# Per-trip completion counting for the overflow-edge gathers on the Pool queue

A Trainium2 kernel in raw Bass, reviewed for correctness before it was run.

## The reference

~~~python
import numpy as np
import jax
import jax.numpy as jnp
def _softmax(x, axis=-1):
    return jax.nn.softmax(x, axis=axis)
def _gelu(x):
    return jax.nn.gelu(x, approximate=True)
def _silu(x):
    return jax.nn.silu(x)
def _sigmoid(x):
    return jax.nn.sigmoid(x)
def _layernorm(x, axis=-1, eps=1e-05):
    m = jnp.mean(x, axis=axis, keepdims=True)
    v = jnp.var(x, axis=axis, keepdims=True)
    return (x - m) / jnp.sqrt(v + eps)
def _scatter_add(tgt, idx, src, axis=0):
    return tgt.at[idx].add(src)
def _segment_sum(src, seg, n):
    return jax.ops.segment_sum(src, seg, n)
kernel_name = 'mk_gnn_preln_d1_gnn_r16_8da1f6'
def setup_inputs(seed: int=0):
    np.random.seed(seed)
    _w = jnp.asarray
    def _rec_inputs():
        import jax
        import jax.numpy as jnp
        _gk = jax.random.key(seed)
        x = -0.000202 + 1 * jax.random.normal(jax.random.fold_in(_gk, 1), (6250, 64), jnp.float32)
        _s = jax.random.randint(jax.random.fold_in(_gk, 2), (100000,), 0, 6250, jnp.int32)
        _d = jax.random.randint(jax.random.fold_in(_gk, 3), (100000,), 0, 6250, jnp.int32)
        _loop = jnp.arange(6250, dtype=jnp.int32)
        src = jnp.concatenate([_s, _d, _loop])
        dst = jnp.concatenate([_d, _s, _loop])
        _o = jnp.argsort(dst, stable=True)
        src = src[_o]
        dst = dst[_o]
        edge_attr_64 = -5.16925e-05 + 1.00005 * jax.random.normal(jax.random.fold_in(_gk, 11), (206250, 64), jnp.float32)
        return (x, src, dst, edge_attr_64)
    x, src, dst, edge_attr_64 = _rec_inputs()
    def _L0_gnn_setup():
        import jax, jax.numpy as jnp
        import numpy as np
        N = 6250
        E = 100000
        C = 64
        H = 64
        L = 4
        EPS_MSG = 1e-07
        LN_EPS = 1e-05
        def _layernorm(x, g, b):
            mu = jnp.mean(x, axis=-1, keepdims=True)
            var = jnp.mean(jnp.square(x - mu), axis=-1, keepdims=True)
            return (x - mu) * jax.lax.rsqrt(var + LN_EPS) * g + b
        def _genconv(h, edge_attr, src, dst, w1, b1, g1, bb1, w2, b2, t):
            msg = jax.nn.relu(h[src] + edge_attr) + EPS_MSG
            m = msg * t
            seg_max = jax.lax.stop_gradient(jax.ops.segment_max(m, dst, num_segments=N))
            ex = jnp.exp(m - seg_max[dst])
            denom = jax.ops.segment_sum(ex, dst, num_segments=N)
            alpha = ex / (denom[dst] + 1e-16)
            agg = jax.ops.segment_sum(msg * alpha, dst, num_segments=N)
            out = h + agg
            z = jax.nn.relu(_layernorm(out @ w1 + b1, g1, bb1))
            return z @ w2 + b2
        key = jax.random.key(seed)
        ks = jax.random.split(key, 16)
        s = 0.05
        return {'x': jax.random.normal(ks[0], (N, C), jnp.float32), 'edge_index': jax.random.randint(ks[1], (2, E), 0, N, jnp.int32), 'edge_attr': jax.random.normal(ks[2], (E, C), jnp.float32), 'enc_node_w': jax.random.normal(ks[3], (C, H), jnp.float32) * s, 'enc_node_b': jnp.zeros((H,), jnp.float32), 'enc_edge_w': jax.random.normal(ks[4], (C, H), jnp.float32) * s, 'enc_edge_b': jnp.zeros((H,), jnp.float32), 'ln_g': jnp.ones((L, H), jnp.float32), 'ln_b': jnp.zeros((L, H), jnp.float32), 'mlp1_w': jax.random.normal(ks[5], (L, H, 2 * H), jnp.float32) * s, 'mlp1_b': jnp.zeros((L, 2 * H), jnp.float32), 'mlp_ln_g': jnp.ones((L, 2 * H), jnp.float32), 'mlp_ln_b': jnp.zeros((L, 2 * H), jnp.float32), 'mlp2_w': jax.random.normal(ks[6], (L, 2 * H, H), jnp.float32) * s, 'mlp2_b': jnp.zeros((L, H), jnp.float32), 't': jnp.ones((L,), jnp.float32)}
    _L0_gnn_all = _L0_gnn_setup()
    _L0_gnn_in = {k: v for k, v in _L0_gnn_all.items() if k in ('enc_node_w', 'enc_node_b', 'enc_edge_w', 'enc_edge_b', 'ln_g', 'ln_b', 'mlp1_w', 'mlp1_b', 'mlp_ln_g', 'mlp_ln_b', 'mlp2_w', 'mlp2_b', 't')}
    del _L0_gnn_all
    return {'x': x, 'src': src, 'dst': dst, 'edge_attr_64': edge_attr_64, 'L0_gnn_enc_node_w': _L0_gnn_in['enc_node_w'], 'L0_gnn_enc_node_b': _L0_gnn_in['enc_node_b'], 'L0_gnn_enc_edge_w': _L0_gnn_in['enc_edge_w'], 'L0_gnn_enc_edge_b': _L0_gnn_in['enc_edge_b'], 'L0_gnn_ln_g': _L0_gnn_in['ln_g'], 'L0_gnn_ln_b': _L0_gnn_in['ln_b'], 'L0_gnn_mlp1_w': _L0_gnn_in['mlp1_w'], 'L0_gnn_mlp1_b': _L0_gnn_in['mlp1_b'], 'L0_gnn_mlp_ln_g': _L0_gnn_in['mlp_ln_g'], 'L0_gnn_mlp_ln_b': _L0_gnn_in['mlp_ln_b'], 'L0_gnn_mlp2_w': _L0_gnn_in['mlp2_w'], 'L0_gnn_mlp2_b': _L0_gnn_in['mlp2_b'], 'L0_gnn_t': _L0_gnn_in['t']}
def reference(x, src, dst, edge_attr_64, L0_gnn_enc_node_w, L0_gnn_enc_node_b, L0_gnn_enc_edge_w, L0_gnn_enc_edge_b, L0_gnn_ln_g, L0_gnn_ln_b, L0_gnn_mlp1_w, L0_gnn_mlp1_b, L0_gnn_mlp_ln_g, L0_gnn_mlp_ln_b, L0_gnn_mlp2_w, L0_gnn_mlp2_b, L0_gnn_t):
    import jax
    import jax.numpy as jnp
    def _L0_gnn_ref(x, edge_index, edge_attr, enc_node_w, enc_node_b, enc_edge_w, enc_edge_b, ln_g, ln_b, mlp1_w, mlp1_b, mlp_ln_g, mlp_ln_b, mlp2_w, mlp2_b, t):
        import jax, jax.numpy as jnp
        import numpy as np
        N = 6250
        E = 100000
        C = 64
        H = 64
        L = 4
        EPS_MSG = 1e-07
        LN_EPS = 1e-05
        def _layernorm(x, g, b):
            mu = jnp.mean(x, axis=-1, keepdims=True)
            var = jnp.mean(jnp.square(x - mu), axis=-1, keepdims=True)
            return (x - mu) * jax.lax.rsqrt(var + LN_EPS) * g + b
        def _genconv(h, edge_attr, src, dst, w1, b1, g1, bb1, w2, b2, t):
            msg = jax.nn.relu(h[src] + edge_attr) + EPS_MSG
            m = msg * t
            seg_max = jax.lax.stop_gradient(jax.ops.segment_max(m, dst, num_segments=N))
            ex = jnp.exp(m - seg_max[dst])
            denom = jax.ops.segment_sum(ex, dst, num_segments=N)
            alpha = ex / (denom[dst] + 1e-16)
            agg = jax.ops.segment_sum(msg * alpha, dst, num_segments=N)
            out = h + agg
            z = jax.nn.relu(_layernorm(out @ w1 + b1, g1, bb1))
            return z @ w2 + b2
        src, dst = (edge_index[0], edge_index[1])
        h = x @ enc_node_w + enc_node_b
        e = edge_attr @ enc_edge_w + enc_edge_b
        h = _genconv(h, e, src, dst, mlp1_w[0], mlp1_b[0], mlp_ln_g[0], mlp_ln_b[0], mlp2_w[0], mlp2_b[0], t[0])
        for i in range(1, L):
            z = jax.nn.relu(_layernorm(h, ln_g[i], ln_b[i]))
            h = h + _genconv(z, e, src, dst, mlp1_w[i], mlp1_b[i], mlp_ln_g[i], mlp_ln_b[i], mlp2_w[i], mlp2_b[i], t[i])
        return jax.nn.relu(_layernorm(h, ln_g[0], ln_b[0]))
    edge_index = jnp.stack([src, dst])
    h = jnp.maximum(_layernorm(x, axis=-1), 0.0)
    x = x + _L0_gnn_ref(h, edge_index, edge_attr_64, L0_gnn_enc_node_w, L0_gnn_enc_node_b, L0_gnn_enc_edge_w, L0_gnn_enc_edge_b, L0_gnn_ln_g, L0_gnn_ln_b, L0_gnn_mlp1_w, L0_gnn_mlp1_b, L0_gnn_mlp_ln_g, L0_gnn_mlp_ln_b, L0_gnn_mlp2_w, L0_gnn_mlp2_b, L0_gnn_t)
    return x
_drawn_inputs = setup_inputs
def setup_inputs(seed=0):
    import zlib
    import numpy as np
    out = dict(_drawn_inputs(seed))
    spreads = {'L0_gnn_enc_node_b': (0.0, 0.1),
     'L0_gnn_enc_edge_b': (0.0, 0.1),
     'L0_gnn_ln_g': (1.0, 0.2),
     'L0_gnn_ln_b': (0.0, 0.1),
     'L0_gnn_mlp1_b': (0.0, 0.1),
     'L0_gnn_mlp_ln_g': (1.0, 0.2),
     'L0_gnn_mlp_ln_b': (0.0, 0.1),
     'L0_gnn_mlp2_b': (0.0, 0.1),
     'L0_gnn_t': (1.0, 0.2)}
    factors = {}
    for name, (base, spread) in spreads.items():
        noise = np.random.default_rng([zlib.crc32(name.encode()), seed]).standard_normal(out[name].shape)
        drawn = base * np.exp(spread * noise) if base else spread * noise
        out[name] = jnp.asarray(drawn.astype(out[name].dtype))
    for name, factor in factors.items():
        out[name] = (out[name] * factor).astype(out[name].dtype)
    return out
~~~

## The kernel before

This version passed the check below.

Parts that the change does not touch are left out, as marked.

~~~python
from contextlib import ExitStack
import numpy as np
import concourse.bass as bass
from concourse import mybir
ACT = mybir.ActivationFunctionType
ALU = mybir.AluOpType
AX = mybir.AxisListType
F32 = mybir.dt.float32
BF16 = mybir.dt.bfloat16
I32 = mybir.dt.int32
N, E, C, L = 6250, 206250, 64, 4
TN = 50
NT = 49
NPAD = 128 * TN
NCH = 1612
W = 132
EPS = 1e-5
NEG = -1e30
LOW = -1e29
class Tok:
    def __init__(self, sem, val):
        self.sem, self.val = sem, val
class Queue:
# ... lines 24 to 27 left out
    def op(self, eng, fn, *waits):
        self.n[eng] += 1
        t = Tok(self.sems[eng], self.n[eng])
        self.q[eng].append((fn, waits, t.sem, 1))
        return t
    def dma(self, eng, fn, sem, total, *waits):
        self.q[eng].append((fn, waits, sem, 16))
        return Tok(sem, total)
    def emit(self, eng, e):
        for fn, waits, sem, inc in self.q[eng]:
# ... lines 38 to 45 left out
class Chain:
    def __init__(self, e, sem, base):
        self.e, self.sem, self.base, self.n = e, sem, base, 0
    def do(self, ins):
        self.n += 1
        ins.then_inc(self.sem, 1)
        return self.n
    def wait(self, n=None):
        self.e.wait_ge(self.sem, self.base + (self.n if n is None else n))
def build(nc, a, out):
    ctx = ExitStack()
    sb = lambda name, shape, dt=F32: ctx.enter_context(nc.sbuf_tensor("sb_" + name, shape, dt))
    ps = lambda name, shape: ctx.enter_context(nc.psum_tensor(name, shape, F32))
    sem = lambda name: ctx.enter_context(nc.semaphore(name))
    dram = lambda name, shape, dt=F32: nc.dram_tensor(name, shape, dt, kind="Internal").ap()
# ... lines 61 to 90 left out
    EBA = sb("EB", [128, 8192])
    GBA = sb("GB", [128, 8192])
    EB = [EBA[:, 4096 * i:4096 * (i + 1)] for i in range(2)]
    GB = [GBA[:, 4096 * i:4096 * (i + 1)] for i in range(2)]
    AB = sb("AB", [128, 4096])
# ... lines 96 to 102 left out
    RM = sb("RM", [128, C])
# ... lines 104 to 112 left out
    SIX = sb("SIX", [128, 8], I32)
    SA, SAT, SG, SV, SM = (sb(n, [128, 512]) for n in ("SA", "SAT", "SG", "SV", "SM"))
# ... lines 115 to 118 left out
    nw = sb("nw", [128, 10])
    heads = sb("heads", [128, NCH], I32)
    junk = [sb(f"junk{i}", [128, NCH], BF16) for i in range(2)]
    cnt, off0, fine, rp = (sb(n, [128, 52]) for n in ("cnt", "off0", "fine", "rp"))
    offi = sb("offi", [128, 52], I32)
    cl0, cls, rnk = (sb(n, [128, TN]) for n in ("cl0", "cls", "rnk"))
    rnki = sb("rnki", [128, TN], I32)
    RUN = [sb(f"RUN{i}", [128, 128]) for i in range(2)]
    sct = [sb(f"sct{i}", [128, 128]) for i in range(2)]
    st6 = sb("st6", [128, TN * 6])
    sm = sb("sm", [128, TN * 10])
    oh = sb("oh", [128, TN * 128], BF16)
    jm = sb("jm", [TN, 1])
    jr = sb("jr", [1, TN * 4])
    jri = sb("jri", [1, TN * 4], I32)
    xn = GBA[:, 0:TN * C]
    tb = GBA[:, 4096:4096 + TN * C]
    dblk = EBA[:, 0:51 * 128].bitcast(I32)
    pdn = [ps(f"pden{i}", [128, 512]) for i in range(2)]
    pnm = [ps(f"pnum{i}", [128, 512]) for i in range(2)]
    psT = ps("psT", [128, 512])
    psE = ps("psE", [128, 512])
    psF = ps("psF", [128, 512])
    ENG = ("pool", "dve", "act", "pe", "sp")
    eng_sem = {k: sem("q_" + k) for k in ENG}
    Q = Queue(eng_sem)
    s_c, s_hd, s_x, s_w, s_tab, s_inv, s_rk = (sem(n) for n in ("s_c", "s_hd", "s_x", "s_w", "s_tab", "s_inv", "s_rk"))
    s_db = [sem(f"s_db{i}") for i in range(4)]
    s_g = [[sem(f"s_g{i}_{q}") for q in range(8)] for i in range(2)]
    s_e = [[sem(f"s_e{i}_{q}") for q in range(8)] for i in range(2)]
    s_at = sem("s_at")
    s_ix0 = [sem(f"s_ix0{i}") for i in range(2)]
    s_ix1 = [sem(f"s_ix1{i}") for i in range(2)]
    s_ixs = [sem(f"s_ixs{i}") for i in range(2)]
    s_sc = [sem(f"s_sc{i}") for i in range(2)]
    (s_add, s_rel, s_stt, s_max, s_rm, s_sub, s_exp, s_mul, s_pq, s_tr, s_ta, s_em, s_ee, s_rpb, s_msk, s_go) = (
        sem(n) for n in ("s_add", "s_rel", "s_stt", "s_max", "s_rm", "s_sub", "s_exp", "s_mul", "s_pq",
                         "s_tr", "s_ta", "s_em", "s_ee", "s_rpb", "s_msk", "s_go"))
    s_own, s_self, s_jt, s_fl = (sem(n) for n in ("s_own", "s_self", "s_jt", "s_fl"))
    (w_d, w_off, w_ix, w_at, w_g, w_tr, w_ta, w_em, w_sub, w_ex) = (
        sem(n) for n in ("w_d", "w_off", "w_ix", "w_at", "w_g", "w_tr", "w_ta", "w_em", "w_sub", "w_ex"))
    (f_d, f_o, f_ot, f_os, f_y, f_v, f_r, f_l, f_yn, f_yt, f_u, f_h, f_z, f_b) = (
        sem(n) for n in ("f_d", "f_o", "f_ot", "f_os", "f_y", "f_v", "f_r", "f_l", "f_yn", "f_yt", "f_u", "f_h", "f_z", "f_b"))
    def ld(eng, o, i, s, total, *w):
        return Q.dma(eng, lambda e: e.dma_start(o, i), s, total, *w)
    k_cst = ld("sp", cst[:, :], a["cst"], s_c, 16)
    k_hd = ld("sp", heads[:, :], a["heads"].to_broadcast([128, NCH]), s_hd, 16)
    z0 = Q.op("pool", lambda e: e.memset(rk[96:128, :], 0.0))
    z1 = Q.op("dve", lambda e: e.memset(webd[:, :], 0.0))
    z2 = Q.op("dve", lambda e: e.memset(wnbd[:, :], 0.0))
    z3 = Q.op("dve", lambda e: e.memset(ob[:, C:], 1.0))
    z4 = Q.op("dve", lambda e: e.memset(one1[:, :], 1.0))
    z5 = Q.op("dve", lambda e: e.memset(epst[:, :], EPS))
    Q.op("dve", lambda e: e.memset(GBA[:, 3200:4096], 0.0))
    Q.op("dve", lambda e: e.memset(GBA[:, 7296:8192], 0.0))
    rk3 = rk[:, :].rearrange("p (t w) -> p t w", w=W)
    k_x = ld("act", rk3[0:125, :, 68:132], a["x"].rearrange("(p t) c -> p t c", t=TN), s_x, 16, z0)
    loads = [(webd[0:64, 0:64], a["we"]), (webd[64:128, 64:128], a["we"]),
             (wnbd[0:64, 0:64], a["wn"]), (wnbd[64:128, 64:128], a["wn"]),
             (w1a[0:64, :].rearrange("c (l k) -> c l k", l=L), a["w1"].rearrange("l c k -> c l k")),
             (w1a[64:65, :], a["b1"].rearrange("l k -> (l k)").unsqueeze(0)),
             (w2s[:, :].rearrange("k (l c) -> k l c", l=L), a["w2"].rearrange("l k c -> k l c")),
             (b2r[:, :], a["b2"].rearrange("l c -> (l c)").unsqueeze(0)),
             (g8[0:L, :], a["g1"]),
             (g8[L:2 * L, :], a["bb1"]),
             (lnr[:, 0:L * C], a["lng"].rearrange("l c -> (l c)").unsqueeze(0).to_broadcast([128, L * C])),
             (lnr[:, L * C:], a["lnb"].rearrange("l c -> (l c)").unsqueeze(0).to_broadcast([128, L * C])),
             (tcol[:, :], a["t"].unsqueeze(0).to_broadcast([128, L])),
             (bnr[:, 0:C], a["bn"].unsqueeze(0).to_broadcast([128, C])),
             (bnr[:, C:], a["be"].unsqueeze(0).to_broadcast([128, C])),
             (jmin[:, :], a["jmin"])]
    for o, i in loads:
        k_w = ld("act", o, i, s_w, 16 * len(loads), z1, z2)
    for o, i in ((trib, tri), (onesb, ones), (iotab, iota)):
        k_b = Q.op("dve", lambda e, o=o, i=i: e.tensor_copy(o[:, :], i), k_cst)
    kc = [k_cst, k_hd]
    for t in range(51):
        kc.append(Q.op("dve", lambda e, t=t: e.tensor_scalar(junk[t % 2][:, :], heads[:, :], ncol[:, t:t + 1], 0.0, ALU.is_lt, ALU.add,
                                                             accum_out=cnt[:, t:t + 1]), k_hd, kc[t]))
    k = Q.op("dve", lambda e: e.tensor_scalar(off0[:, 0:51], cnt[:, 0:51], -1.0, 0.0, ALU.add, ALU.max), kc[-1])
# ... lines 199 to 201 left out
    for i, ts in enumerate(grp):
        for t in ts:
            k_d = Q.dma("pool", lambda e, t=t: e.indirect_dma_start(
                dblk[:, 128 * t:128 * (t + 1)], None, a["dst"], bass.IndirectOffsetOnAxis(offi[:, t:t + 1], 0)),
                *((s_db[i], 16 * (len(ts) - (2 if i == 0 else 0))) if t > 1 else (s_sc[t], 16)), k_off)
            k_db.append(k_d)
    k_db = [k_db[t] if t < 2 else k_db[ts[-1]] for ts in grp for t in ts]
# ... lines 209 to 304 left out
    V = (25, 24)
    qs = lambda b, q: b[:, 512 * (7 - q):512 * (8 - q)]
    q3 = lambda b, q: qs(b, q).rearrange("p (j c) -> p j c", c=C)
    at = lambda buf, T, base, n, w: buf[:, bass.ds(T * w + base, n)]
    def tiles(e, body, tail):
        for l in range(L):
            body(l, 0, 0, l * V[0], False)
            with e.Fori(0, (NT - 1) // 2) as i:
                body(l, 1, i * 2 + 1, i + l * V[1], True)
                body(l, 0, i * 2 + 2, i + (l * V[0] + 1), True)
            tail(l)
    class Code:
        def __init__(self, e):
            self.e, self.cur, self.nxt, self.old = e, e.alloc_register("cur"), e.alloc_register("nxt"), e.alloc_register("old")
            e.reg_mov(self.cur, 0)
            e.reg_load(self.nxt, jt[0][0:1, 0:1])
        def first(self):
            self.e.wait_ge(s_jt, 1)
            self.e.reg_load(self.nxt, jt[1][0:1, 0:1])
        def take(self):
            self.e.reg_mov(self.old, self.e.snap(self.cur))
            self.e.reg_mov(self.cur, self.e.snap(self.nxt))
            self.v = self.e.snap(self.cur)
            return self.v & 127
        def ahead(self, l, T):
            self.e.reg_load(self.nxt, jt[min(l, 1)][0:1, bass.ds(T + 1, 1)])
            return self.e.snap(self.nxt) & 127
        def own(self):
            return (self.v >> 7) & 1
        def more(self):
            return self.v >> 8
        def last_more(self):
            return self.e.snap(self.old) >> 8
    def steps(e, cd, reg, body):
        with e.If(cd.more() > 0):
            with e.Fori(0, cd.more()):
                n = e.snap(reg)
                body(n)
                e.reg_add(reg, n, 1)
    def pool(e):
        Q.emit("pool", e)
        for w in ready:
            e.wait_ge(w.sem, w.val)
        cd = Code(e)
        qa, qb = e.alloc_register("qa"), e.alloc_register("qb")
        wn = e.alloc_register("wn")
        for r in (qa, qb, wn):
            e.reg_mov(r, 0)
        def wait(*pairs):
            for s, v in pairs:
                e.wait_ge(s, v)
            e.sem_inc(s_go, 1)
        def fetch(par, T, vis, J):
            e.tensor_copy(rpb[par][:, :], at(rpa, T, 0, 3, 3)).then_inc(s_rpb, 1)
            wait((s_rpb, T + 1))
            with e.If(J > 0):
                e.indirect_dma_start(ixb[par][:, :], None, a["src"], bass.IndirectOffsetOnAxis(rpb[par][:, 0:1], 0)).then_inc(s_ix0[par], 16)
                e.indirect_dma_start(AB[:, 2048:4096], None, a["attr"], bass.IndirectOffsetOnAxis(rpb[par][:, 1:2], 0)).then_inc(s_at, 16)
                with e.If(J > 32):
                    e.indirect_dma_start(AB[:, 0:2048], None, a["attr"], bass.IndirectOffsetOnAxis(rpb[par][:, 2:3], 0)).then_inc(s_at, 16)
                with e.Else():
                    e.inc_swdge_sem([s_at], [16])
        def scatter(l, par):
            e.indirect_dma_start(tab[(l + 1) % 2] if l < L - 1 else out, bass.IndirectOffsetOnAxis(idb[par][:, 0:1], 0),
                                 zs[par][:, :], None).then_inc(s_sc[par], 16)
        def body(l, par, T, vis, prev):
            J = cd.take()
            if l == 0 and not prev:
                fetch(0, 0, 0, J)
            if l > 0 and not prev:
                for i in range(2):
                    e.wait_ge(s_sc[i], 16 * V[i] * l + 16)
            wait((s_pq, e.snap(qb if prev else qa) * 2 + 1),
                 (s_ix0[par], vis * 16 + 16) if l == 0 else (s_ix1[par], (vis - V[par]) * 16 + 16))
            def g(j):
                p = 63 - j
                e.indirect_dma_start(GB[par][:, C * p:C * (p + 1)], None, tab[l % 2],
                                     bass.IndirectOffsetOnAxis(ixb[par][:, p:p + 1], 0)).then_inc(s_g[par][j // 8], 16)
            def part(j, end):
                if j < end:
# ... lines 385 to 387 left out
                    with e.Else():
                        e.inc_swdge_sem([s_g[par][j // 8]], [16 * (end - j)])
            def quarters(q, end):
                if q < end:
                    with e.If(J > 8 * q):
                        with e.If(J > 8 * q + 7):
                            for j in range(8 * q, 8 * q + 8):
                                g(j)
                        with e.Else():
                            part(8 * q, 8 * q + 8)
                        quarters(q + 1, end)
                    with e.Else():
                        e.inc_swdge_sem(s_g[par][q:end], [128] * (end - q))
            if l == 0:
                quarters(0, 1)
            else:
                with e.If(cd.own() > 0):
                    e.inc_swdge_sem([s_g[par][0]], [16])
                with e.Else():
                    g(0)
                with e.If(J > 7):
                    for j in range(1, 8):
                        g(j)
                with e.Else():
                    part(1, 8)
            Jn = cd.ahead(l, T)
            if l == 0:
                w = [(s_tr, (e.snap(qa) + ((J + 7) >> 3)) * 4)]
                if prev:
                    w += [(s_add, e.snap(qa)), (s_ixs[1 - par], (vis + par) * 16)]
                wait(*w)
                fetch(1 - par, T + 1, vis + par, Jn)
            quarters(1, 2)
            if prev:
                with e.If(T > 1):
                    wait((f_z, T + (l * NT - 1)))
                    scatter(l, par)
            quarters(2, 8)
            def more(n):
                wait((w_off, n + 1))
                e.indirect_dma_start(SIX[:, :], None, a["src"], bass.IndirectOffsetOnAxis(sidx[:, 0:1], 0)).then_inc(w_ix, 16)
                e.indirect_dma_start(SA[:, :], None, a["attr"], bass.IndirectOffsetOnAxis(sidx[:, 1:2], 0)).then_inc(w_at, 16)
                wait((w_ix, n * 16 + 16))
                for j in range(8):
                    e.indirect_dma_start(SG[:, C * j:C * (j + 1)], None, tab[l % 2],
                                         bass.IndirectOffsetOnAxis(SIX[:, j:j + 1], 0)).then_inc(w_g, 16)
            steps(e, cd, wn, more)
            e.reg_mov(qb, e.snap(qa))
            e.reg_add(qa, e.snap(qa), (J + 7) >> 3)
        def tail(l):
            for par in (1, 0):
                e.wait_ge(f_z, (l + 1) * NT - par)
                scatter(l, par)
            cd.first()
        tiles(e, body, tail)
        for i in range(2):
            e.wait_ge(s_sc[i], 16 * V[i] * L + 16)
    def dve(e):
        Q.emit("dve", e)
        for w in ready:
            e.wait_ge(w.sem, w.val)
        cd = Code(e)
        qr, wn, wd = (e.alloc_register(n) for n in ("qr", "wn", "wd"))
        for r in (qr, wn, wd):
            e.reg_mov(r, 0)
        KD = [21] * (L - 1) + [20]
        chain = {}
        def newton(ch, o):
            e.wait_ge(f_r, ch.r)
            ch.do(e.scalar_tensor_tensor(out=nw[:, o + 2:o + 3], in0=mv[:, 1:2], scalar=EPS, in1=nw[:, o + 1:o + 2], op0=ALU.add, op1=ALU.mult))
            ch.wait()
            ch.do(e.scalar_tensor_tensor(out=nw[:, o + 3:o + 4], in0=nw[:, o + 2:o + 3], scalar=-0.5, in1=nw[:, o + 1:o + 2], op0=ALU.mult, op1=ALU.mult))
            ch.wait()
            ch.do(e.scalar_tensor_tensor(out=nw[:, o:o + 1], in0=nw[:, o + 3:o + 4], scalar=1.5, in1=nw[:, o + 1:o + 2], op0=ALU.add, op1=ALU.mult))
            ch.wait()
        def sums(l, par, T, qend):
            ch = Chain(e, f_d, T * KD[l] + l * NT * KD[0])
            e.wait_ge(s_pq, qend * 2 + 1)
            view = lambda p: p[:, :].rearrange("p (s c) -> p c s", c=C)
            ch.do(e.tensor_reduce(den[:, :], view(pdn[par]), AX.X, ALU.add))
            ch.do(e.tensor_reduce(num[:, :], view(pnm[par]), AX.X, ALU.add))
        def beyond(l, par, T, qend):
            v = lambda b: b[:, :].rearrange("p (j c) -> p j c", c=C)
            vc = lambda b: b[:, :].rearrange("p (j c) -> p c j", c=C)
            def more(n):
                ch = Chain(e, w_d, e.snap(wd))
                ch.wait()
                ch.do(e.tensor_scalar(soff[:, :], soff[:, :], -8.0, None, ALU.add))
                ch.do(e.tensor_scalar(smd[:, :], smd[:, :], 8.0, None, ALU.add))
                ch.wait()
                ch.do(e.tensor_scalar(sidx[:, 0:1], soff[:, :], 0.0, None, ALU.max))
                e.tensor_scalar(sidx[:, 1:2], soff[:, :], 0.0, 64.0, ALU.max, ALU.mult).then_inc(w_off, 1)
                ch.do(e.tensor_scalar(smk[:, :], iota[:, 0:8], smd[:, 0:1], NEG, ALU.is_lt, ALU.mult))
                e.wait_ge(w_em, n * 4 + 4)
                e.wait_ge(w_g, n * 128 + 128)
                ch.do(e.tensor_tensor(SV[:, :], SG[:, :], pnm[1 - par][:, :], ALU.add))
                ch.wait()
                ch.do(e.tensor_scalar(SV[:, :], SV[:, :], 0.0, None, ALU.max))
                ch.wait()
                ch.do(e.scalar_tensor_tensor(out=v(SM), in0=v(SV), scalar=tcol[:, l:l + 1],
                                             in1=smk[:, :].unsqueeze(2).to_broadcast([128, 8, C]), op0=ALU.mult, op1=ALU.add))
                ch.wait()
                ch.do(e.tensor_reduce(sqm[:, :], vc(SM), AX.X, ALU.max))
                ch.wait()
                ch.do(e.tensor_tensor(smx[:, :], RM[:, :], sqm[:, :], ALU.max))
                ch.wait()
                ch.do(e.tensor_tensor(sdl[:, :], RM[:, :], smx[:, :], ALU.subtract))
                e.tensor_tensor(v(SM), v(SM), smx[:, :].unsqueeze(1).to_broadcast([128, 8, C]), ALU.subtract).then_inc(w_sub, 1)
                e.wait_ge(w_ex, n + 1)
                ch.do(e.tensor_tensor(den[:, :], den[:, :], sdl[:, :], ALU.mult))
                ch.do(e.tensor_tensor(num[:, :], num[:, :], sdl[:, :], ALU.mult))
                ch.do(e.tensor_tensor(SV[:, :], SV[:, :], SM[:, :], ALU.mult))
                ch.do(e.tensor_reduce(ssd[:, :], vc(SM), AX.X, ALU.add))
                ch.do(e.tensor_copy(RM[:, :], smx[:, :]))
                ch.wait()
                ch.do(e.tensor_tensor(den[:, :], den[:, :], ssd[:, :], ALU.add))
                ch.do(e.tensor_reduce(ssn[:, :], vc(SV), AX.X, ALU.add))
                ch.wait()
                ch.do(e.tensor_tensor(num[:, :], num[:, :], ssn[:, :], ALU.add))
                e.reg_add(wd, ch.base, ch.n)
            with e.If(cd.more() > 0):
                base = e.snap(wd)
                sums(l, par, T, qend)
                e.wait_ge(f_d, (T * KD[l] + l * NT * KD[0]) + 2)
                e.tensor_scalar(soff[:, :], at(rk, T, 2, 1, W), 0.0, None, ALU.add).then_inc(w_d, 1)
                e.tensor_scalar(smd[:, :], at(rk, T, 3, 1, W), 0.0, None, ALU.add).then_inc(w_d, 1)
                e.reg_add(wd, base, 2)
            steps(e, cd, wn, more)
            with e.If(cd.more() > 0):
                base = e.snap(wd)
                e.wait_ge(w_d, base)
                e.memset(smk[:, :], 0.0).then_inc(w_d, 1)
                e.reg_add(wd, base, 1)
        def stage(k, l, par, F, vis):
            g = F + l * NT
            if k == 0:
# ... lines 524 to 533 left out
                e.tensor_tensor(ob[:, 0:C], ag[:, :], at(rk, F, 4, C, W), ALU.add).then_inc(f_o, 1)
                return
            ch = chain[0]
            if k == 1:
                e.wait_ge(f_y, g + 1)
                ch.do(e.bn_stats(bst[:, :], psF[:, 128:256]))
                e.wait_ge(s_sc[par], vis * 16 + 16)
                ch.wait()
                ch.do(e.tensor_scalar(idb[par][:, :], at(rk, F, 1, 1, W), 0.0, None, ALU.add))
# ... lines 543 to 559 left out
            else:
# ... lines 561 to 575 left out
                assert ch.n == KD[l], ch.n
        def body(l, par, T, vis, prev):
            nq = (cd.take() + 7) >> 3
            qb = e.snap(qr)
            e.tensor_scalar(mask[:, :], iota[:, 0:C], at(rk, T, 3, 1, W), NEG, ALU.is_lt, ALU.mult).then_inc(s_msk, 1)
            if l == 0:
                e.wait_ge(s_ix0[par], vis * 16 + 16)
                e.tensor_tensor(eq[:, :], ixb[par][:, 63:64], at(rk, T, 1, 1, W), ALU.is_equal).then_inc(s_own, 1)
                e.wait_ge(s_own, T * 2 + 1)
                e.scalar_tensor_tensor(out=at(own, T, 0, 1, 1), in0=at(rk, T, 0, 1, W), scalar=0.0, in1=eq[:, :],
                                       op0=ALU.is_equal, op1=ALU.max).then_inc(s_own, 1)
            else:
                with e.If(cd.own() > 0):
                    e.tensor_tensor(GB[par][:, 63 * C:64 * C], at(rk, T, 4, C, W), bnr[:, C:2 * C], ALU.add).then_inc(s_self, 1)
                with e.Else():
                    e.sem_inc(s_self, 1)
            def add(q):
                if l and q == 0:
                    e.wait_ge(s_self, T + ((l - 1) * NT + 1))
                e.wait_ge(s_g[par][q], vis * 128 + 128)
                e.wait_ge(s_e[par][q], vis * 16 + 16)
                e.tensor_tensor(qs(EB[par], q), qs(EB[par], q), qs(GB[par], q), ALU.add).then_inc(s_add, 1)
            def logits(q):
# ... lines 599 to 610 left out
                else:
                    e.wait_ge(s_rm, qb + q)
                    e.tensor_tensor(RM[:, :], RM[:, :], m, ALU.max).then_inc(s_rm, 1)
            def sub(q):
                if q == 0:
                    e.wait_ge(s_rm, qb + nq)
                e.tensor_tensor(q3(GB[par], q), q3(GB[par], q), RM[:, :].unsqueeze(1).to_broadcast([128, 8, C]),
                                ALU.subtract).then_inc(s_sub, 1)
            def weigh(q):
                e.wait_ge(s_exp, qb + (q + 1))
                e.tensor_tensor(qs(EB[par], q), qs(EB[par], q), qs(GB[par], q), ALU.mult).then_inc(s_mul, 1)
            upd = lambda k: stage(k, l, 1 - par, T - 1, prev_vis(l, par, vis)) if prev else None
            add(0)
            with e.If(nq > 1):
                add(1)
            logits(0)
            if prev:
                with e.If(cd.last_more() < 1):
                    sums(l, 1 - par, T - 1, qb)
# ... lines 630 to 635 left out
            cd.ahead(l, T)
            with e.If(nq > 3):
                add(3)
            with e.If(nq > 2):
                logits(2)
            upd(2)
            with e.If(nq > 4):
                add(4)
            with e.If(nq > 3):
                logits(3)
            upd(3)
            upd(4)
            def first(q):
                if q == 8:
                    return logits(7)
                with e.If(nq > q):
                    add(q)
                    logits(q - 1)
                    first(q + 1)
                with e.Else():
                    if q > 5:
                        logits(q - 1)
                    else:
                        with e.If(nq > 4):
                            logits(4)
            def second(q):
                if q == 8:
                    return weigh(7)
                with e.If(nq > q):
                    sub(q)
                    weigh(q - 1)
                    second(q + 1)
                with e.Else():
                    weigh(q - 1)
            first(5)
            sub(0)
            second(1)
            beyond(l, par, T, qb + nq)
            e.reg_add(qr, qb, nq)
        def prev_vis(l, par, vis):
            if par == 1:
                return vis + (l * V[0] - l * V[1])
            return vis + (l * V[1] - l * V[0] - 1)
        def tail(l):
            with e.If(cd.more() < 1):
                sums(l, 0, NT - 1, e.snap(qr))
            if l == 0:
                e.wait_ge(s_fl, 1)
                e.tensor_reduce(owm[:, :], psT[0:TN, 0:128], AX.X, ALU.min).then_inc(s_own, 1)
                e.wait_ge(s_fl, 2)
                e.scalar_tensor_tensor(out=jt[1][:, :], in0=psE[0:1, 0:TN], scalar=128.0, in1=jt[0][:, :], op0=ALU.mult, op1=ALU.add).then_inc(s_jt, 1)
            for k in range(5):
                stage(k, l, 0, NT - 1, l * V[0] + V[0] - 1)
            cd.first()
        tiles(e, body, tail)
    def act(e):
        e.preload_act_table_set("natural_log_exp_and_others")
        Q.emit("act", e)
        for w in ready:
            e.wait_ge(w.sem, w.val)
        cd = Code(e)
        qr, wn = e.alloc_register("qr"), e.alloc_register("wn")
        e.reg_mov(qr, 0)
        e.reg_mov(wn, 0)
        def up(base, q):
            e.wait_ge(s_tr, (base + (q + 1)) * 4)
            if q > 1:
                e.wait_ge(s_em, (base + (q - 1)) * 4)
            e.activation(ATs[q % 2][:, :], psT[:, :], ACT.Copy).then_inc(s_ta, 1)
        def down(par, base, q, qb):
            if q == 0 and qb is not None:
                e.wait_ge(s_pq, qb * 2 + 1)
            e.wait_ge(s_em, (base + (q + 1)) * 4)
            e.activation(qs(EB[par], q), psE[:, :], ACT.Copy).then_inc(s_ee, 1)
        def stage(k, l, F):
            g = F + l * NT
            if k == 0:
                e.wait_ge(f_ot, g + 1)
                e.activation(oT[:, :], psF[0:C + 1, 0:128], ACT.Copy).then_inc(f_os, 1)
            elif k == 2:
                e.wait_ge(f_yt, g + 1)
                e.activation(us[:, :], psF[:, 256:384], ACT.Relu, scale=g1c[:, l:l + 1], bias=g1c[:, L + l:L + l + 1]).then_inc(f_u, 1)
            elif k in (1, 3):
# ... lines 719 to 722 left out
                e.activation(nw[:, o + 1:o + 2], nw[:, o + 4:o + 5], ACT.Exp, scale=-0.5).then_inc(f_r, 1)
        def body(l, par, T, vis, prev):
            nq = (cd.take() + 7) >> 3
            qb = e.snap(qr)
            if l == 0 and not prev:
                def ahead(q):
                    if q == 8:
                        return down(0, 0, 7, None)
                    with e.If(nq > q):
                        up(0, q)
# ... lines 733 to 746 left out
            def edges(k, last):
                if l:
                    return
                with e.If(nqn > k):
                    up(base, k)
# ... lines 752 to 759 left out
            def first(q):
                if q == 8:
                    return edges(7, True)
                with e.If(nq > q):
                    relu(q)
# ... lines 765 to 774 left out
            for k in range(4):
                with e.If(nq > k + 1):
                    relu(k + 1)
                if prev:
                    stage(k, l, T - 1)
                edges(k, False)
            first(5)
            exp(0)
            second(1)
            def more(n):
                e.wait_ge(w_tr, n * 4 + 4)
                e.activation(SAT[:, :], pdn[1 - par][:, :], ACT.Copy).then_inc(w_ta, 1)
                e.wait_ge(w_sub, n + 1)
                e.activation(sdl[:, :], sdl[:, :], ACT.Exp)
                e.activation(SM[:, :], SM[:, :], ACT.Exp).then_inc(w_ex, 1)
            steps(e, cd, wn, more)
            e.reg_add(qr, qb, nq)
        def tail(l):
# ... lines 793 to 796 left out
    def pe(e):
# ... lines 798 to 805 left out
        def edges(T, nqn, base, between):
# ... lines 807 to 817 left out
            def both(q, end):
                if q == 8:
                    return down(7)
                with e.If(nqn > q):
                    up(q)
# ... lines 823 to 827 left out
            with e.If(nqn > 0):
                e.wait_ge(s_at, T * 32 + 32)
                up(0)
                both(1, 2)
            between()
            with e.If(nqn > 1):
                both(2, 9)
        def stage(k, l, F):
            g = F + l * NT
            if k == 0:
                e.wait_ge(f_o, g + 1)
                e.transpose(psF[:, 0:128], ob[:, :], ident).then_inc(f_ot, 1)
                e.wait_ge(f_os, g + 1)
                e.matmul(psF[:, 128:256], oT[:, :], w1a[:, 128 * l:128 * (l + 1)], start=True, stop=True).then_inc(f_y, 1)
            else:
                e.wait_ge(f_yn, g + 1)
                e.transpose(psF[:, 256:384], yn[:, :], ident).then_inc(f_yt, 1)
                e.wait_ge(f_u, g + 1)
                e.matmul(psF[:, 384:448], us[:, :], w2s[:, C * l:C * (l + 1)], start=True, stop=False)
                e.matmul(psF[:, 384:448], one1[:, :], b2r[:, C * l:C * (l + 1)], start=False, stop=True).then_inc(f_h, 1)
        def body(l, par, T, vis, prev):
            nq = (cd.take() + 7) >> 3
            qb = e.snap(qr)
            if l == 0 and not prev:
                edges(0, nq, 0, lambda: None)
            nqn = (cd.ahead(l, T) + 7) >> 3
            upd = lambda k: stage(k, l, T - 1) if prev else None
            upd(0)
            if l == 0:
                edges(T + 1, nqn, qb + nq, lambda: upd(1))
            else:
                upd(1)
            def total(q):
                e.wait_ge(s_exp, qb + (q + 1))
                e.matmul(pdn[par][:, :], ident, qs(GB[par], q), start=q == 0, stop=True, skip_group_check=True).then_inc(s_pq, 1)
                e.wait_ge(s_mul, qb + (q + 1))
                e.matmul(pnm[par][:, :], ident, qs(EB[par], q), start=q == 0, stop=True, skip_group_check=True).then_inc(s_pq, 1)
                if q < 7:
                    with e.If(nq > q + 1):
                        total(q + 1)
            total(0)
            def more(n):
                e.wait_ge(w_at, n * 16 + 16)
                for j in range(4):
                    e.transpose(pdn[1 - par][:, 128 * j:128 * (j + 1)], SA[:, 128 * j:128 * (j + 1)], ident).then_inc(w_tr, 1)
                e.wait_ge(w_ta, n + 1)
                for j in range(4):
                    e.matmul(pnm[1 - par][:, 128 * j:128 * (j + 1)], SAT[:, 128 * j:128 * (j + 1)], webd[:, :], start=True, stop=True).then_inc(w_em, 1)
            steps(e, cd, wn, more)
            e.reg_add(qr, qb, nq)
        def tail(l):
            if l == 0:
                e.wait_ge(s_own, 2 * NT)
                e.transpose(psT[0:TN, 0:128], own[:, :], ident).then_inc(s_fl, 1)
                e.wait_ge(s_own, 2 * NT + 1)
                e.transpose(psE[0:1, 0:TN], owm[:, :], ident[0:TN, 0:TN]).then_inc(s_fl, 1)
            stage(0, l, NT - 1)
            stage(1, l, NT - 1)
            cd.first()
        tiles(e, body, tail)
    def sp(e):
        Q.emit("sp", e)
        for w in ready:
            e.wait_ge(w.sem, w.val)
        cd = Code(e)
        qa, qb = e.alloc_register("qa"), e.alloc_register("qb")
        e.reg_mov(qa, 0)
        e.reg_mov(qb, 0)
        def body(l, par, T, vis, prev):
            nq = (cd.take() + 7) >> 3
            cd.ahead(l, T)
            rows = lambda q: eell[bass.ds(T * 1024 + 128 * q, 128), :]
            if l == 0:
                e.wait_ge(s_ix0[par], vis * 16 + 16)
                e.dma_start(ixD[bass.ds(T * 128, 128), :], ixb[par][:, :]).then_inc(s_ixs[par], 16)
            else:
                if l == 1 and not prev:
                    for i in range(2):
                        e.wait_ge(s_ixs[i], 16 * V[i])
                        for q in range(8):
                            e.wait_ge(s_e[i][q], 16 * V[i])
                e.wait_ge(s_pq, e.snap(qb if prev else qa) * 2 + 1)
                e.dma_start(ixb[par][:, :], ixD[bass.ds(T * 128, 128), :]).then_inc(s_ix1[par], 16)
            base = e.snap(qa)
            def quarter(q):
                if q == 8:
                    return
                with e.If(nq > q):
                    if l == 0:
# ... lines 917 to 921 left out
                with e.Else():
                    for r in range(q, 8):
                        e.sem_inc(s_e[par][r], 16)
            quarter(0)
            e.reg_mov(qb, e.snap(qa))
# ... lines 927 to 934 left out
def _layout(x, src, dst, edge_attr_64, w):
# ... lines 936 to 947 left out
    jmin[0, NT:] = 0.0
    return {
        "x": f(x),
        "src": np.concatenate([np.zeros(64, src.dtype), f(src)]).reshape(-1, 1),
# ... lines 952 to 959 left out
def kernel(**inputs):
# ... lines 961 to 965 left out
    a = {k: nc.dram_tensor(k, v.shape, mybir.dt.from_np(v.dtype), kind="ExternalInput").ap() for k, v in arrays.items()}
    out = nc.dram_tensor("out", (128 * NT, C), F32, kind="ExternalOutput").ap()
    build(nc, a, out)
    r = _run(nc, [arrays], core_ids=[0])
    return r.results[0]["out"][:N]
~~~

## The change

Nodes with more edges than the 64 slots of a tile are finished by extra trips of eight edges each. The change stops the DMA semaphores `w_ix`, `w_at` and `w_g` from growing with the number of trips: Pool waits for each trip's full count, then subtracts it again. The matrix and vector engines now follow two plain step counters, `w_a` and `w_gd`, which Pool raises once the data has landed. Before the first extra trip of a tile, Pool also drains the gathers, scatters and prefetches it still has in flight.

~~~diff
--- before.py
+++ after.py
@@ -154,10 +154,10 @@
     (s_add, s_rel, s_stt, s_max, s_rm, s_sub, s_exp, s_mul, s_pq, s_tr, s_ta, s_em, s_ee, s_rpb, s_msk, s_go) = (
         sem(n) for n in ("s_add", "s_rel", "s_stt", "s_max", "s_rm", "s_sub", "s_exp", "s_mul", "s_pq",
                          "s_tr", "s_ta", "s_em", "s_ee", "s_rpb", "s_msk", "s_go"))
     s_own, s_self, s_jt, s_fl = (sem(n) for n in ("s_own", "s_self", "s_jt", "s_fl"))
-    (w_d, w_off, w_ix, w_at, w_g, w_tr, w_ta, w_em, w_sub, w_ex) = (
-        sem(n) for n in ("w_d", "w_off", "w_ix", "w_at", "w_g", "w_tr", "w_ta", "w_em", "w_sub", "w_ex"))
+    (w_d, w_off, w_ix, w_at, w_g, w_a, w_gd, w_tr, w_ta, w_em, w_sub, w_ex) = (
+        sem(n) for n in ("w_d", "w_off", "w_ix", "w_at", "w_g", "w_a", "w_gd", "w_tr", "w_ta", "w_em", "w_sub", "w_ex"))
     (f_d, f_o, f_ot, f_os, f_y, f_v, f_r, f_l, f_yn, f_yt, f_u, f_h, f_z, f_b) = (
         sem(n) for n in ("f_d", "f_o", "f_ot", "f_os", "f_y", "f_v", "f_r", "f_l", "f_yn", "f_yt", "f_u", "f_h", "f_z", "f_b"))
     def ld(eng, o, i, s, total, *w):
         return Q.dma(eng, lambda e: e.dma_start(o, i), s, total, *w)
@@ -340,8 +340,12 @@
             with e.Fori(0, cd.more()):
                 n = e.snap(reg)
                 body(n)
                 e.reg_add(reg, n, 1)
+    def prev_vis(l, par, vis):
+        if par == 1:
+            return vis + (l * V[0] - l * V[1])
+        return vis + (l * V[1] - l * V[0] - 1)
     def pool(e):
         Q.emit("pool", e)
         for w in ready:
             e.wait_ge(w.sem, w.val)
@@ -426,12 +430,23 @@
             def more(n):
                 wait((w_off, n + 1))
                 e.indirect_dma_start(SIX[:, :], None, a["src"], bass.IndirectOffsetOnAxis(sidx[:, 0:1], 0)).then_inc(w_ix, 16)
                 e.indirect_dma_start(SA[:, :], None, a["attr"], bass.IndirectOffsetOnAxis(sidx[:, 1:2], 0)).then_inc(w_at, 16)
-                wait((w_ix, n * 16 + 16))
+                e.wait_ge(w_ix, 16)
+                e.wait_ge(w_at, 16)
+                e.sem_inc(w_a, 1)
                 for j in range(8):
                     e.indirect_dma_start(SG[:, C * j:C * (j + 1)], None, tab[l % 2],
                                          bass.IndirectOffsetOnAxis(SIX[:, j:j + 1], 0)).then_inc(w_g, 16)
+                e.wait_ge(w_g, 128)
+                e.inc_swdge_sem([w_ix, w_at, w_g], [16, 16, 128], mode="sub")
+                e.sem_inc(w_gd, 1)
+            with e.If(cd.more() > 0):
+                wait(*((s_g[par][q], vis * 128 + 128) for q in range(8)))
+                if prev:
+                    wait((s_sc[par], vis * 16 + 16), (s_sc[1 - par], prev_vis(l, par, vis) * 16 + 16))
+                if l == 0:
+                    wait((s_ix0[1 - par], (vis + par) * 16 + 16), (s_at, T * 32 + 64))
             steps(e, cd, wn, more)
             e.reg_mov(qb, e.snap(qa))
             e.reg_add(qa, e.snap(qa), (J + 7) >> 3)
         def tail(l):
@@ -478,9 +493,9 @@
                 ch.do(e.tensor_scalar(sidx[:, 0:1], soff[:, :], 0.0, None, ALU.max))
                 e.tensor_scalar(sidx[:, 1:2], soff[:, :], 0.0, 64.0, ALU.max, ALU.mult).then_inc(w_off, 1)
                 ch.do(e.tensor_scalar(smk[:, :], iota[:, 0:8], smd[:, 0:1], NEG, ALU.is_lt, ALU.mult))
                 e.wait_ge(w_em, n * 4 + 4)
-                e.wait_ge(w_g, n * 128 + 128)
+                e.wait_ge(w_gd, n + 1)
                 ch.do(e.tensor_tensor(SV[:, :], SG[:, :], pnm[1 - par][:, :], ALU.add))
                 ch.wait()
                 ch.do(e.tensor_scalar(SV[:, :], SV[:, :], 0.0, None, ALU.max))
                 ch.wait()
@@ -671,12 +686,8 @@
             sub(0)
             second(1)
             beyond(l, par, T, qb + nq)
             e.reg_add(qr, qb, nq)
-        def prev_vis(l, par, vis):
-            if par == 1:
-                return vis + (l * V[0] - l * V[1])
-            return vis + (l * V[1] - l * V[0] - 1)
         def tail(l):
             with e.If(cd.more() < 1):
                 sums(l, 0, NT - 1, e.snap(qr))
             if l == 0:
@@ -866,9 +877,9 @@
                     with e.If(nq > q + 1):
                         total(q + 1)
             total(0)
             def more(n):
-                e.wait_ge(w_at, n * 16 + 16)
+                e.wait_ge(w_a, n + 1)
                 for j in range(4):
                     e.transpose(pdn[1 - par][:, 128 * j:128 * (j + 1)], SA[:, 128 * j:128 * (j + 1)], ident).then_inc(w_tr, 1)
                 e.wait_ge(w_ta, n + 1)
                 for j in range(4):
~~~

## The check

The check is the build for the chip, then a run in the instruction-level simulator with its race detector on. The run must end, and the outputs must be finite and agree with the reference within bounds. The ways it can end:

A. it passes
B. a data race: two accesses to the same memory (SBUF, PSUM or DRAM) that nothing orders, a PSUM bank conflict among them
C. a semaphore race: a wait that different increments can meet, or an increment or clear that is not ordered with a wait and can change what the wait sees
D. deadlock or hang: instructions wait on each other for ever, whether the build finds the cycle, the simulator stops, or the run times out
E. NaN or inf turns up in an output or on the way
F. wrong values: finite, but they differ from the reference by more than the check allows
G. a read of memory that was never written or still holds another tile's data, or an access out of bounds
H. the build refuses the kernel: no space, an operand or instruction that the hardware rules do not allow, or a check of the builder such as low-precision accumulation
I. the chip stops the program with an error

## The review, before the run

**When the new code runs.** Everything new at run time sits under `cd.more() > 0` or inside `steps`, which tests the same thing. `more` is the code word shifted right by 8, the count of eight-edge trips beyond 64 slots. In-degree here is 1 plus a binomial of mean 200000/6250 = 32 and deviation about 5.7. Exceeding 64 needs at least 64 successes; the tail is about 4e-7 per node, or 0.003 over 6250 nodes. The drawn graph almost surely never enters it, so the run should follow the old path plus one untaken branch per tile.

**Counts in the drain, if it runs.**
- `s_g[par][q]` rises by 128 per visit for every `q`, by gathers or by `inc_swdge_sem`. `vis * 128 + 128` is right, including the `own` case (16 plus seven gathers).
- `s_sc[par]`: 16 from setup plus 16 per scatter. By visit `vis`, `vis` scatters of that parity have been issued, so `vis * 16 + 16` is exact. `prev_vis` gives i + l·V[0] for parity 1 and i + l·V[1] for parity 0, which matches the other buffer.
- `s_ix0[1 - par]`: tile T+1 has visit `vis + par`; correct.
- `s_at`: after the prefetch of T+1 the total is 32(T+2) = `T * 32 + 64`; correct.
- Edge case: at T = 48 the next code is 0 and `fetch` increments neither `s_ix0` nor `s_at`, so both layer-0 waits would hang if the last tile had extra trips. That needs `more` above 0 there. If tiles descend in degree, it would need over 6144 nodes above 64 edges, impossible with 206250 edges. The ranking lines are not shown, but on this graph no tile has extra trips.

**Data order within a trip.** PE reads `SA` after `w_a`, raised after `e.wait_ge(w_at, 16)`. DVE reads `SG` after `w_gd`, raised after `e.wait_ge(w_g, 128)`, which is 8 × 16. The full increment is what shows that data has landed, as the Trainium skill's "DMA: Bandwidth & Descriptors" states. `SIX`, `SA` and `SG` are overwritten only after the next `w_off`, which DVE sends after `w_em` and after its own read of `SG`. `sidx` is rewritten only after `w_gd`. No new wait cycle appears: Pool waits only on DMAs and on `w_off`, whose increment in a trip precedes DVE's waits on `w_em` and `w_gd`.

**Least trusted place.** `e.inc_swdge_sem([w_ix, w_at, w_g], [16, 16, 128], mode="sub")` followed by `e.sem_inc(w_gd, 1)`. If the subtraction completes later than the plain increment, the next `e.wait_ge(w_ix, 16)` could pass on the old 16. The Trainium skill's "PSUM — Partial Sum Buffer" warns that a sequencer increment does not prove an earlier engine instruction completed. That would be a semaphore race on a graph with a hub, but a dynamic detector sees only executed trips. Only Pool waits on the three reset semaphores now; both outside waits were replaced.

**Build.** Two more semaphores bring the total to about 103 of the 256 on the core, of which some are reserved. `prev_vis` moves outward and uses `V`, defined above it; DVE still reaches it by closure. Register-valued waits such as `vis * 128 + 128` already exist on DVE, and Pool already forms similar ones. The `mode="sub"` form is not used elsewhere in the shown code, so refusal of that operand is the main risk that does not depend on the graph.

**Numerics, layouts, PSUM.** No arithmetic, shape or bank use changes. No new buffer is read, so uninitialised reads are unchanged.

Chances: A 0.81, B 0.02, C 0.05, D 0.03, E 0.00, F 0.01, G 0.01, H 0.07, I 0.00.

Forecast: A

## The result

The version passed the check.

## Which parts matter

Each of these was run through the same check:

- the change without its part at lines 430 to 430 (from `wait((w_ix, n * 16 + 16))`) of the kernel before: passed the check
- the change without its part at lines 434 to 434 (from `steps(e, cd, wn, more)`) of the kernel before: passed the check

## Why

The two runs with a part left out decide most of this. Together they show that the overflow trip body never executes on the drawn graph.

**Run without the part at line 430.** This run restores `wait((w_ix, n * 16 + 16))` and loses `e.sem_inc(w_a, 1)`, the only increment of `w_a`. The tensor engine still has `e.wait_ge(w_a, n + 1)` at the top of its `more`. A single trip would have left that wait at 1 against a semaphore stuck at 0, and the run would not have ended. It passed, so `cd.more()` was 0 for every tile in every layer.

**Run without the part at line 434.** This run loses the drain, the `mode="sub"` line and `e.sem_inc(w_gd, 1)`, the only increment of `w_gd`. The Vector engine's `e.wait_ge(w_gd, n + 1)` would have hung in the same way. It passed too.

The in-degrees explain the zero. Each node has itself plus about 32 edges, with a spread near 5.7, and a trip needs more than 64 in one node.

**What does execute.** Pool evaluates the new `with e.If(cd.more() > 0):` once per tile in each layer and skips the block. `cd.more()` uses `self.v`, snapped in `take()`. The later `cd.ahead` loads `nxt`, not `cur`, so the test sees the current tile's code. `prev_vis` moved outward with its formula intact, so the Vector engine's `idb` waits keep their values. No arithmetic, buffer or bank use changed.

**The build.** It accepted the two new semaphores, about 103 in all by the lines shown, and `inc_swdge_sem(..., mode="sub")`, which has no other use in the code shown.

**A slip that would have broken it (not run).** The `If` around the drain matters. At T = 48 in layer 0 the visit number is 24. `fetch` increments neither `s_at` nor `s_ix0` when its `J` is 0, which `jmin[0, NT:] = 0.0` suggests for the code after the last tile. `s_at` would then stand at 49 × 32 = 1568 against a wait for `T * 32 + 64` = 1600. `s_ix0[1]` would stand at 24 × 16 = 384 against 400. On that reading, Pool would wait for ever without the guard.

**The trip itself, by reading only (not run).** `SIX` and `SA` are covered by `e.wait_ge(w_ix, 16)` and `e.wait_ge(w_at, 16)`. `SG` is covered by `e.wait_ge(w_g, 128)`, which is 8 × 16. `SA` is refilled only after the next `w_off`, which the Vector engine sends after its `w_em` wait and so after the transposes. Both outside waits on the reset semaphores were replaced. Had the tensor engine kept `n * 16 + 16` on `w_at`, the second trip would have hung, because `w_at` falls back by 16 each trip.

**Not settled.** Nothing shows the drain counts, the subtraction, or the order of the subtraction against the next `e.wait_ge(w_ix, 16)` at work. The race detector gave no complaint, but no run put those lines in front of it as executed instructions. A graph with a node above 64 edges remains open, including the T = 48 case if its tile had extra trips.

## On a chip

For this graph, the untaken branch adds one test on Pool per tile and layer, by the code; its time on a chip was not measured. For a graph with a larger node, the reset of `w_ix`, `w_at` and `w_g` is open: the Trainium skill's "DMA: Bandwidth & Descriptors" supports the full-count waits before it, but nothing shown says when the subtraction becomes visible to the following wait.

## The review in hindsight

The forecast was right, and the deciding step was the first one: "The drawn graph almost surely never enters it", worked out from the in-degree tail at about 0.003 over all nodes. The runs with parts left out turn that estimate into a fact, since either one would have hung on a single trip.

The count checks of the drain hold when redone on the lines shown, and the T = 48 case was found with its cause. Its dismissal had two grounds: tiles descending in degree, which the review marked as not shown, and the absence of trips on this graph. The runs confirm the second, which settles the case here without the first.

One statement was an assumption: "a dynamic detector sees only executed trips". Nothing shown says outright how the detector treats a branch that is not taken, though the check is described as a run with the detector on, and the passes fit the statement. The doubt over `mode="sub"` at build time was fair, and the build answered it.

## What to carry to other kernels

When a change sits behind a data-dependent branch, work out first whether the test input takes the branch; a pass shows that the build accepted a path that never ran, but not how that path behaves at run time. Removing the only increment of a semaphore awaited on that path is a cheap test: if the run still passes, a wait there for more than the semaphore's starting value was never reached. When a semaphore is reset each trip, check that every engine that waited on its growing count has been moved to another counter, check what orders the reset before the next wait on that semaphore, and check drain totals at the last tile, where a prefetch may add nothing.
